# A change to a kernel

A Trainium2 kernel in raw Bass. Each change is traced through the code before it is run; then its result is given, and at the end why.

## The inputs

From the reference program:

~~~python
kernel_name = 'mk_conv_preact_d2_conv_nchw96_10e7d9'
~~~

The reference program's inputs, by name, type and shape:

~~~text
x: float32 [2, 96, 256, 256]
L0_conv_norm1_w: float32 [96]
L0_conv_norm1_b: float32 [96]
L0_conv_wq: float32 [96, 64]
L0_conv_wk: float32 [96, 64]
L0_conv_wv: float32 [96, 96]
L0_conv_wproj: float32 [96, 96]
L0_conv_norm2_w: float32 [96]
L0_conv_norm2_b: float32 [96]
L0_conv_fc1_w: float32 [96, 192]
L0_conv_fc1_b: float32 [192]
L0_conv_dw_w: float32 [192, 1, 5, 5]
L0_conv_dw_b: float32 [192]
L0_conv_fc2_w: float32 [192, 96]
L0_conv_fc2_b: float32 [96]
L1_conv_Wf: float32 [256, 96]
L1_conv_bf: float32 [256]
L1_conv_Wv: float32 [256, 96]
L1_conv_bv: float32 [256]
L1_conv_Wp: float32 [96, 256]
L1_conv_bp: float32 [96]
L1_conv_sim_alpha: float32 [1]
L1_conv_sim_beta: float32 [1]
~~~

## The kernel

This version passes the check below. Parts that the changes do not touch are left out, as marked.

~~~python
from contextlib import ExitStack
import numpy as np
import concourse.bass as bass
from concourse import mybir
F32 = mybir.dt.float32
BF16 = mybir.dt.bfloat16
ALU = mybir.AluOpType
ACT = mybir.ActivationFunctionType
AX = mybir.AxisListType
B, C, H, W = 2, 96, 256, 256
HW = H * W
P = 128
T = 512
GROUP = C // 32
EPS = 1e-5
EPS0 = 1e-5
PS, STEP = 16, 14
# ... lines 18 to 20 left out
QK = HEADS * DQ
VW = 32
MLP = 192
# ... lines 24 to 32 left out
HD = H1 * D1
BS = 32
def constants():
    ident = np.eye(P, dtype=np.float32)
    groups = np.zeros((C, C), np.float32)
    for g in range(0, C, GROUP):
        groups[g:g + GROUP, g:g + GROUP] = 1.0 / GROUP
    centre = (np.eye(C) - np.full((C, C), 1.0 / C)).astype(np.float32)
    mean = np.full((C, C), 1.0 / C, np.float32)
    part, halves = np.arange(P), P // B // (C // GROUP)
    pairs = (part[:, None] // halves == part[None] // halves).astype(np.float32) / halves
    fold = (part[:, None] % (P // B) // halves == np.arange(C)[None] // GROUP).astype(np.float32) / halves
    batch = (part[:, None] // (P // B) == np.arange(B)[None]).astype(np.float32)
    sel = np.zeros((P, C), np.float32)
    sel[::32] = 1.0
    channel, feature = np.arange(P), np.arange(HD)
    same = (channel[:, None] // D1 == channel[None] // D1).astype(np.float32)
# ... lines 50 to 56 stand in the diff
    return (t - m + unroll) // unroll
def after(eng, s, per, t, k=0):
    v = t * per + k
    if not isinstance(v, int) or v > 0:
        eng.wait_ge(s, v)
def pipeline(eng, n, unroll, ahead, behind, step, peel=1, tail=0):
    first, start = -ahead, max(behind, peel)
# ... lines 64 to 66 left out
    for t in range(first, start):
# ... lines 68 to 76 left out
def stage_stats(nc, e, tag):
    N = 4096
    CH = B * C * HW // (P * N)
    SUB = N // T
    with ExitStack() as ctx:
        def sb(name, shape):
            return ctx.enter_context(nc.sbuf_tensor(f"{tag}_{name}", shape, F32))
        xin = sb("xin", [P, 2, N])
        moments = sb("moments", [P, CH * SUB * 6])
        pairs, fold, batch = sb("pairs", [P, P]), sb("fold", [P, C]), sb("batch", [P, B])
        mv = sb("mv", [P, 2])
        diff, spread = sb("diff", [P, 1]), sb("spread", [P, 1])
        both = sb("both", [P, 2, B])
# ... lines 90 to 95 left out
        summed = ctx.enter_context(nc.semaphore(f"{tag}_summed"))
# ... lines 97 to 100 left out
        def _(sp):
# ... lines 102 to 106 left out
            for t, name in ((pairs, "c_pairs"), (fold, "c_fold"), (batch, "c_batch")):
                sp.dma_start(t[:], e.aps[name]).then_inc(consts, 16)
        @block.vector
        def _(dve):
            dve.nop().then_inc(used, 2)
            with dve.Fori(0, CH // 2) as i:
                for k in range(2):
                    dve.wait_ge(loaded[k], 16 * i + 16)
                    for s in range(SUB):
                        last = nc.vector.bn_stats(
                            moments[:, bass.ds(((2 * i + k) * SUB + s) * 6, 6)], xin[:, k, s * T:(s + 1) * T])
                    last.then_inc(used, 1)
# ... lines 119 to 125 left out
            nc.vector.tensor_tensor(spread[:], spread[:], mv[:, 1:2], ALU.add).then_inc(done, 1)
            dve.wait_ge(consts, 3 * 16)
            nc.vector.tensor_scalar(both[:, 0], batch[:], mv[:, 0:1], None, ALU.mult).then_inc(done, 1)
            dve.wait_ge(done, 4)
            nc.vector.tensor_scalar(both[:, 1], batch[:], spread[:], None, ALU.mult).then_inc(done, 1)
# ... lines 131 to 138 left out
        def _(pe):
            pe.wait_ge(consts, 3 * 16)
            pe.wait_ge(done, 1)
            nc.tensor.matmul(pm[:, 0, 0:1], pairs[:], mv[:, 0:1], start=True, stop=True).then_inc(summed, 1)
# ... lines 143 to 149 left out
def stage_affine(nc, e, gain, shift, tag):
    NT = HW // T
    with ExitStack() as ctx:
        def sb(name, shape):
            return ctx.enter_context(nc.sbuf_tensor(f"{tag}_{name}", shape, F32))
# ... lines 155 to 162 left out
        summed = ctx.enter_context(nc.semaphore(f"{tag}_summed"))
        block = ctx.enter_context(nc.Block())
        @block.vector
        def _(dve):
# ... lines 167 to 175 left out
            nc.vector.tensor_tensor(spread[:], spread[:], mv[:, :, 1], ALU.add).then_inc(done, 1)
# ... lines 177 to 182 left out
        def _(pe):
            pe.wait_ge(done, 2)
            nc.tensor.matmul(pm[:, 0, 0:B], e.groups[:], mv[:, :, 0], start=True, stop=True).then_inc(summed, 1)
            pe.wait_ge(done, 6)
            nc.tensor.matmul(pm[:, 1, 0:B], e.groups[:], spread[:], start=True, stop=True).then_inc(summed, 1)
# ... lines 188 to 191 left out
def stage_norm1(nc, e):
    U = 2
    NT = 4
    N = NT * T
    CH = HW // N
    LAG = 1
    with ExitStack() as ctx:
        def sb(name, shape):
            return ctx.enter_context(nc.sbuf_tensor(f"n1_{name}", shape, F32))
# ... lines 201 to 207 left out
        pv = ctx.enter_context(nc.psum_tensor("n1_pv", [C, NT, T], F32))
        loaded = [sem(f"loaded{m}") for m in range(U)]
        stored = [sem(f"stored{m}") for m in range(U)]
        prep, prepmm = sem("prep"), sem("prepmm")
        centred, squared, varied, logged, inverted, normed = (
            sem(n) for n in ("centred", "squared", "varied", "logged", "inverted", "normed"))
# ... lines 214 to 238 left out
        def _(pe):
            for b in range(B):
                nc.tensor.matmul(pv[:, b, 0:1], e.centre[:], e.shift0[:, b:b + 1], start=True, stop=True).then_inc(prepmm, 1)
            pe.wait_ge(prep, B + B)
            for b in range(B):
                def centre(g, m, s):
# ... lines 245 to 248 left out
                def vary(g, m, s):
                    after(pe, squared, NT, g, s + 1)
                    after(pe, logged, NT, g - 1, s + 1)
                    nc.tensor.matmul(pv[:, s, :], e.mean[:], sq[:, s, :], start=True, stop=True).then_inc(varied, 1)
# ... lines 253 to 256 left out
        def _(act):
            act.preload_act_table_set("natural_log_exp_and_others")
            act.wait_ge(prep, B + B)
            for b in range(B):
# ... lines 261 to 264 left out
                def invert(g, m, s):
                    after(act, varied, NT, g, s + 1)
                    after(act, normed, NT, g - 1, s + 1)
                    nc.scalar.activation(rstd[:, s, :], pv[:, s, :], ACT.Ln, bias=e.eps[0:C, :]).then_inc(logged, 1)
                    after(act, logged, NT, g, s + 1)
                    nc.scalar.activation(rstd[:, s, :], rstd[:, s, :], ACT.Exp, scale=-0.5).then_inc(inverted, 1)
# ... lines 271 to 274 left out
        def _(dve):
            for b in range(B):
                nc.vector.tensor_scalar(wc[:, b, :], e.centre[:], e.gain0[:, b:b + 1], None, ALU.mult).then_inc(prep, 1)
            dve.wait_ge(prepmm, B)
            for b in range(B):
                nc.vector.tensor_copy(bc[:, b:b + 1], pv[:, b, 0:1]).then_inc(prep, 1)
            dve.wait_ge(prep, B + B)
            for b in range(B):
                g0 = b * CH
                def step(t, m, has):
# ... lines 285 to 289 left out
                    for s in range(NT):
                        after(dve, inverted, NT, g, s + 1)
                        nc.vector.scalar_tensor_tensor(
                            out=yout[:, m, s * T:(s + 1) * T], in0=pc[:, s, :], scalar=bc[:, b:b + 1],
                            in1=rstd[:, s, :], op0=ALU.add, op1=ALU.mult).then_inc(normed, 1)
                pipeline(dve, CH, U, 0, U, step)
def stage_attend(nc, e):
    NP = NSTRIP * NSTRIP
    NW = NSTRIP
    TOK = PS * PS
# ... lines 300 to 304 left out
    with ExitStack() as ctx:
        ctx.enter_context(nc.cleanup_on_exit())
        def sb(name, shape, dt=F32):
            return ctx.enter_context(nc.sbuf_tensor(f"at_{name}", shape, dt))
# ... lines 309 to 316 left out
        w_in = sb("w_in", [C, 2 * QK + C])
# ... lines 318 to 332 left out
        psS = ctx.enter_context(nc.psum_tensor("at_psS", [P, 2, T], F32))
        psT = ctx.enter_context(nc.psum_tensor("at_psT", [P, 2, 2, T], F32))
        psO = ctx.enter_context(nc.psum_tensor("at_psO", [P, T], F32))
        psM = ctx.enter_context(nc.psum_tensor("at_psM", [P, T], F32))
# ... lines 337 to 375 left out
        def _(pe):
# ... lines 377 to 379 left out
            def s_unit(t, m, u):
                b, nt, hp = u // 4, u // 2 % 2, u % 2
                after(pe, s_max, 8, t, u - 1)
                for h in (2 * hp, 2 * hp + 1):
                    mm = nc.tensor.matmul(psS[:, u % 2, (h % 2) * TOK:(h % 2 + 1) * TOK],
# ... lines 385 to 387 left out
            def t_unit(t, m, u):
                b, hp = u // 2, u % 2
                after(pe, t_exp, 4, t, u - 1)
                for h in (2 * hp, 2 * hp + 1):
                    for kt in range(2):
                        mm = nc.tensor.matmul(psT[:, u % 2, h % 2, kt * TOK:(kt + 1) * TOK],
# ... lines 394 to 396 left out
            def pv(t, m, b):
# ... lines 398 to 401 left out
                for kt in range(2):
                    for h in range(HEADS):
                        mm = nc.tensor.matmul(psO[h * VW:(h + 1) * VW, b * TOK:(b + 1) * TOK],
# ... lines 405 to 408 left out
            def step(t, m, has):
# ... lines 410 to 441 left out
                if has(t + 2):
                    after(pe, qk_hi, 1, t + 2, 1)
                    after(pe, qk_rest, 1, t + 2, 1)
                    for g in range(4):
                        mm = nc.tensor.matmul(psM[:, g * P:(g + 1) * P], xw[:, n % 2, g * P:(g + 1) * P],
# ... lines 447 to 586 left out
        def _(pool):
# ... lines 588 to 605 left out
            def stage(i, j):
# ... lines 607 to 609 left out
                for b in range(B):
                    last = nc.gpsimd.tensor_copy(
# ... lines 612 to 614 left out
            def split(p):
                part = one(parts, p % 2)
                after(pool, qk_rest, 1, p, 1)
                after(pool, qk_lo, 1, p)
                nc.gpsimd.tensor_copy(part[:, 1, :], rest[:]).then_inc(qk_mid, 1)
                after(pool, qk_mid, 1, p, 1)
                nc.gpsimd.tensor_tensor(part[:, 2, :], rest[:], part[:, 1, :], ALU.subtract).then_inc(qk_lo, 1)
# ... lines 622 to 644 left out
            def finish(i, part):
# ... lines 646 to 653 left out
                if part == 1:
# ... lines 655 to 665 left out
                    else:
                        for b in range(B):
                            top = mine[:, b * PS:b * PS + n, :]
                            last = nc.gpsimd.tensor_tensor(top, top, theirs[:, (b + 1) * PS - n:(b + 1) * PS, :], ALU.add)
                        last.then_inc(fin, 1)
                if part == 2:
# ... lines 672 to 675 left out
                    else:
                        for b in range(B):
                            for r in range(0, n, 2):
                                top = mine[:, b * PS + r:b * PS + r + 2, :]
                                last = nc.gpsimd.tensor_tensor(top, top, half[:].unsqueeze(1).to_broadcast([C, 2, W]), ALU.mult)
# ... lines 681 to 739 left out
def stage_expand(nc, e):
    U = 2
    NT = 4
    RW = 4
    HB = RW * W
    N = B * HB
    CH = H // RW
    MA = P
    MB = MLP - MA
    RT = T // W
    Q = P // NT
    NH = NT + B
    with ExitStack() as ctx:
        def sb(name, shape, dt=F32):
            return ctx.enter_context(nc.sbuf_tensor(f"ex_{name}", shape, dt))
# ... lines 755 to 763 left out
        sel = sb("sel", [P, C])
# ... lines 765 to 769 left out
        pv = ctx.enter_context(nc.psum_tensor("ex_pv", [P, T], F32))
        pr = ctx.enter_context(nc.psum_tensor("ex_pr", [C, 2, T], F32))
        ph = ctx.enter_context(nc.psum_tensor("ex_ph", [P, 2, T], F32))
        w_in, prep, prep_mm = sem("w_in"), sem("prep"), sem("prep_mm")
# ... lines 774 to 776 left out
        summed, joined, centred, squared, varied, logged, inverted, spread, normed, h_mm, h_act = (
# ... lines 778 to 828 left out
        def _(pe):
# ... lines 830 to 834 left out
            for h in range(2):
                mm = nc.tensor.matmul(pv[h * MB:(h + 1) * MB, 1:2], w1[:, MA:MLP], vecs[:, 1:2], start=True, stop=True)
# ... lines 837 to 843 left out
            def hidden_b(t, o, b):
                k = 3 * b + 2
                after(pe, h_act, NH, t, k - 1)
                for h in range(2):
                    s = 2 * b + h
                    mm = nc.tensor.matmul(ph[h * MB:(h + 1) * MB, k % 2, :], w1c[:, MA:MLP], yt[:, o, s * T:(s + 1) * T],
                                          start=True, stop=True)
                mm.then_inc(h_mm, 1)
            def centre(t, n, s):
# ... lines 853 to 855 left out
            def share(t, p):
# ... lines 857 to 859 left out
                for s in (2 * p, 2 * p + 1):
                    mm = nc.tensor.matmul(pr[:, s % 2, :], sel[s * Q:(s + 1) * Q, :], rstd[s * Q:(s + 1) * Q, :], start=True, stop=True)
                mm.then_inc(spread, 1)
            def step(t, m, has):
                n, o = (m + 1) % U, (m - 1) % U
                if has(t):
                    after(pe, squared, NT, t, NT)
                    after(pe, logged, 1, t)
                    for s in range(NT):
                        mm = nc.tensor.matmul(pv[s * Q:(s + 1) * Q, :], e.mean[:, 0:Q], sq[:, s, :], start=True, stop=True)
# ... lines 870 to 920 left out
        def _(dve):
# ... lines 922 to 930 left out
            def step(t, m, has):
# ... lines 932 to 941 left out
                if has(t):
                    for s in range(NT):
# ... lines 944 to 946 left out
                        nc.vector.scalar_tensor_tensor(
                            out=yt[:, m, s * T:(s + 1) * T].rearrange("c (s q) -> c q s", s=PH),
                            in0=tin[:, m, s * T:(s + 1) * T].rearrange("c (q s) -> c q s", s=PH), scalar=e.shift0[:, s // 2:s // 2 + 1],
                            in1=pr[:, s % 2, :].rearrange("c (q s) -> c q s", s=PH), op0=ALU.add, op1=ALU.mult).then_inc(normed, 1)
            pipeline(dve, CH, U, 1, 0, step)
def stage_conv(nc, e):
# ... lines 953 to 955 left out
    JN = NS // JG
    NO = B * (WB + 1)
    Q0 = RS - 1 - PAD
    with ExitStack() as ctx:
        def sb(name, shape, dt=F32):
            return ctx.enter_context(nc.sbuf_tensor(f"cv_{name}", shape, dt))
# ... lines 962 to 992 left out
        ps = ctx.enter_context(nc.psum_tensor("cv_ps", [P, 2, JG, T], F32))
# ... lines 994 to 1023 left out
        def _(pe):
            def step(t, m, has):
# ... lines 1026 to 1028 left out
                for sh in range(2):
                    for j in range(JG):
                        mm = nc.tensor.matmul(ps[:, m % 2, j, 0:JN * NO].rearrange("p (k b o) -> p (k b) o", k=JN, b=B),
# ... lines 1032 to 1034 left out
                mm.then_inc(c_mm, 1)
# ... lines 1036 to 1054 left out
        def _(dve):
            HP = P // 2
            def step(t, m, has):
# ... lines 1058 to 1062 left out
                for h in range(2):
                    rows = slice(h * HP, (h + 1) * HP)
                    nc.vector.tensor_tensor(z[rows, m].rearrange("p k b w -> p (k b) w"),
                                            d[rows, m % 2].rearrange("p j (q o) -> p (j q) o", o=WB + 1)[:, :, h:h + WB],
                                            hin[rows, m, :, :, 1:1 + WB].rearrange("p k b w -> p (k b) w"), ALU.add).then_inc(added, 1)
            pipeline(dve, MLP, U, 0, U, step)
def stage_contract(nc, e):
    U = 4
    NT = 4
    RW = 4
    HB = RW * W
    N = B * HB
# ... lines 1075 to 1077 left out
    with ExitStack() as ctx:
        def sb(name, shape, dt=F32):
            return ctx.enter_context(nc.sbuf_tensor(f"ct_{name}", shape, dt))
# ... lines 1081 to 1087 left out
        ps = ctx.enter_context(nc.psum_tensor("ct_ps", [C, NT, T], F32))
        w_in, prep = sem("w_in"), sem("prep")
# ... lines 1090 to 1105 left out
        def _(sp):
            sp.dma_start(w2[:], e.aps["L0_conv_fc2_w"].rearrange("(g c) n -> c g n", g=G)).then_inc(w_in, 16)
            sp.dma_start(b2[:], column(e.aps["L0_conv_fc2_b"])).then_inc(w_in, 16)
            for t in range(-U, CH + 1):
# ... lines 1110 to 1119 left out
                if 0 <= t - 1:
                    o = (m - 1) % U
                    after(sp, done, NT, t)
                    for r0, rows, row, k in pieces(t - 1):
                        here, there = slice(r0 * W, (r0 + rows) * W), slice(row * W, (row + rows) * W)
# ... lines 1125 to 1128 left out
        def _(pe):
            pe.wait_ge(w_in, 32)
            def step(t, m, has):
                pe.wait_ge(loaded[m], arrived(t, m, G + 1))
                for s in range(NT):
                    after(pe, done, NT, t - 1, s + 1)
                    for k in range(G):
                        mm = nc.tensor.matmul(ps[:, s, :], w2[:, k, :], zin[:, m, k, :, s, :],
                                              start=(k == 0), stop=(k == G - 1))
                    mm.then_inc(f_mm, 1)
            pipeline(pe, CH, U, 0, 0, step, tail=U)
        @block.scalar
        def _(act):
            act.wait_ge(prep, 1)
# ... lines 1143 to 1148 left out
        def _(dve):
            dve.wait_ge(w_in, 32)
            nc.vector.tensor_scalar(shift[:], e.shift0[:], b2[:], None, ALU.add).then_inc(prep, 1)
            def step(t, m, has):
# ... lines 1153 to 1157 left out
                for s in range(NT):
                    row = slice(s * W, (s + 1) * W)
                    after(dve, f_mm, NT, t, s + 1)
                    nc.vector.tensor_tensor(out[:, m, :, row].rearrange("c b (i s) -> c b i s", s=PH),
                                            ps[:, s, :].rearrange("c (s b i) -> c b i s", s=PH, b=B),
                                            uin[:, m, :, row].rearrange("c b (i s) -> c b i s", s=PH), ALU.add).then_inc(done, 1)
# ... lines 1164 to 1169 left out
def stage_cluster(nc, e):
    U = 2
    N = BS * BS
    NB = (H // BS) * (W // BS)
    PR = W // BS
    Q = 4
    NQ = N // Q
    HM = H1 * NC1
    F = HD // P
    K1 = C + 1
# ... lines 1180 to 1184 left out
    with ExitStack() as ctx:
        def sb(name, shape, dt=F32):
            return ctx.enter_context(nc.sbuf_tensor(f"cl_{name}", shape, dt))
# ... lines 1188 to 1191 left out
        wfc, wvc = sb("wfc", [P, F, K1]), sb("wvc", [P, F, K1])
        wpo = sb("wpo", [C, HD])
        wft, wvt = sb("wft", [K1, HD]), sb("wvt", [K1, HD])
        wpt = sb("wpt", [P, F, C])
        bp = sb("bp", [C, 1])
        same = sb("same", [P, P])
        headc = sb("headc", [P, F, HM])
        first = sb("first", [P, 2 * Q * H1, NC1])
# ... lines 1200 to 1205 stand in the diff
        fc, vc, vcb = (sb(n, [P, U, F, NC1]) for n in ("fc", "vc", "vcb"))
        fcs, n2c, rcn, cn = (sb(n, [P, F * NC1]) for n in ("fcs", "n2c", "rcn", "cn"))
        cnbd = sb("cnbd", [P, F, HM])
        dsb = sb("dsb", [K1, HM])
        gt = sb("gt", [P, U, Q * 2, K1])
        rn, cos = sb("rn", [P, NQ]), sb("cos", [P, NQ])
        z = sb("z", [P, U, NQ])
        sel, sel1, seln = (sb(n, [P, 2 * Q * H1]) for n in ("sel", "sel1", "seln"))
        best, lead = sb("best", [P, 2 * Q * H1]), sb("lead", [P, 2 * Q * H1])
        nwt, nwt2 = sb("nwt", [P, F * NC1]), sb("nwt2", [P, F * NC1])
        win = sb("win", [P, 2 * Q * H1, NC1])
# ... lines 1217 to 1227 stand in the diff
        ps_gt = pb("ps_gt", [P, 4, P])
        ps_o = pb("ps_o", [C, 2, T])
        ps_s = pb("ps_s", [P, T])
# ... lines 1231 to 1237 stand in the diff
        @block.sync
        def _(sp):
            loads = ((wfc[:, :, 0:C], a["L1_conv_Wf"].rearrange("(f c) k -> c f k", f=F)),
                     (wvc[:, :, 0:C], a["L1_conv_Wv"].rearrange("(f c) k -> c f k", f=F)),
# ... lines 1242 to 1248 stand in the diff
                sp.dma_start(d, s).then_inc(w_in, 16)
            for b in range(B):
                def step(t, m, has):
                    s = t + b * (H // BS)
                    if has(t + 1):
                        if has(t - 1) or b:
# ... lines 1255 to 1258 left out
                    if has(t):
                        after(sp, S["o_done"], 2 * PR, s, 2 * PR)
                        sp.dma_start(e.out[b][:, bass.ds(t * (BS * W), BS * W)],
                                     xs[:, m].rearrange("c r w -> c (r w)")).then_inc(x_out[m], 16)
                pipeline(sp, H // BS, 2, 1, 1, step)
            for m in range(2):
                sp.wait_ge(x_out[m], 16 * B * (H // BS) // 2)
        def project(t, u):
# ... lines 1267 to 1280 stand in the diff
                    w, f, h = project(gi, u)
                    if u >= 2:
                        after(pe, S["pooled"], UN, gi, u - 1)
                    else:
                        after(pe, S["pooled"], UN, gi, u - 1)
                    nc.tensor.matmul(ps_p[:, u % 2, :], w[:, f * P:(f + 1) * P], g[:, m, h * T:(h + 1) * T],
                                     start=True, stop=True).then_inc(S["p_mm"], 1)
                def turn(gi, m, r):
                    after(pe, S["gt_sb"], 2, gi, r)
                    for k in range(4):
                        mm = nc.tensor.transpose(ps_gt[:, k, 0:K1], g[:, m, (4 * r + k) * P:(4 * r + k + 1) * P],
                                                 e.ident[0:K1, 0:K1])
                    mm.then_inc(S["gt_mm"], 1)
                def step(t, m, has):
                    i = t + g0
                    A, Bk, Ck = has(t + 1), has(t), has(t - 1)
                    n = (m + 1) % U
                    if A:
# ... lines 1299 to 1305 stand in the diff
                        after(pe, S["zs"], 2, i - 1, 2)
                        after(pe, S["sc_sb"], 1, i - 1)
                        for k in range(2):
                            mm = nc.tensor.transpose(ps_st[:, 0, k * P:(k + 1) * P], z[:, n, k * P:(k + 1) * P], e.ident[:])
                        mm.then_inc(S["st_mm"], 1)
                    if A:
# ... lines 1312 to 1314 left out
                    if A:
                        unit(i + 1, n, 2)
                    if Bk:
                        after(pe, S["cos_sb"], 1, i)
                        for f in range(F):
                            for q in range(Q):
                                nc.tensor.matmul(ps_dn[q * HM:(q + 1) * HM, 0, :], headc[:, f, :], fsq[:, m, f, q * NQ:(q + 1) * NQ],
                                                 start=(f == 0), stop=(f == F - 1), skip_group_check=True)
                    if Bk:
                        after(pe, S["cnbd_sb"], 1, i, 1)
                        for f in range(F):
                            mm = nc.tensor.matmul(ps_s[0:K1, 0:HM], wfc[:, f, :], cnbd[:, f, :], start=(f == 0), stop=(f == F - 1))
                        mm.then_inc(S["d_mm"], 1)
                    if A:
                        unit(i + 1, n, 3)
                    if Bk:
                        after(pe, S["d_sb"], 1, i, 1)
                        for q in range(Q):
                            mm = nc.tensor.matmul(ps_dn[q * HM:(q + 1) * HM, 1, :], dsb[:], g[:, m, q * NQ:(q + 1) * NQ],
                                                  start=True, stop=True, skip_group_check=True)
                        mm.then_inc(S["dn_mm"], 1)
                        turn(i, m, 1)
                    if Ck:
                        after(pe, S["simm_sb"], 1, i - 1, 1)
                        for k in range(2):
                            mm = nc.tensor.transpose(ps_st[:, 1, k * P:(k + 1) * P], simm[:, k, :], e.ident[:])
                        mm.then_inc(S["sc_mm"], 1)
# ... lines 1342 to 1369 stand in the diff
                    if Ck:
                        after(pe, S["nums"], 2, i - 1, 2)
                        for f in range(F):
                            mm = nc.tensor.matmul(ps_s[0:HM, 0:C], num[:, f, :], wpt[:, f, :], start=(f == 0), stop=(f == F - 1))
                        mm.then_inc(S["gg_mm"], 1)
# ... lines 1375 to 1394 stand in the diff
                    par = ((t // PR) % 2) if isinstance(t, int) else (t // PR) % 2
                    act.wait_ge(x_in, (t // PR) * 16 + (16 + 16 * (H // BS) * b))
                    src = xs[:, bass.ds(par, 1), :, bass.ds((t % PR) * BS, BS)]
                    nc.scalar.activation(g[0:C, m].rearrange("c (o r w) -> c o r w", o=1, w=BS), src, ACT.Identity,
                                         bias=e.shift1[:, b:b + 1], scale=e.gain1[:, b:b + 1]).then_inc(S["g_sb"], 1)
# ... lines 1400 to 1403 left out
                def turned(gi, m, r):
                    after(act, S["gt_mm"], 2, gi, r + 1)
                    nc.scalar.copy(gt[:, m, 4 * r:4 * r + 4, :], ps_gt[:, :, 0:K1]).then_inc(S["gt_sb"], 1)
                def step(t, m, has):
                    i = t + g0
                    A, Bk, Ck = has(t + 1), has(t), has(t - 1)
                    n = (m + 1) % U
                    if A:
                        after(act, S["dn_mm"], 1, i - 1, 1)
                        square(i + 1, n, 0)
                    if Bk:
                        after(act, S["c2_max"], 1, i, 1)
                        nc.scalar.activation(rcn[:], n2c[:], ACT.Ln, scale=SC).then_inc(S["logged"], 1)
                        after(act, S["logged"], 2, i, 1)
                        nc.scalar.activation(rcn[:], rcn[:], ACT.Exp, bias=lnsc[:], scale=-0.5).then_inc(S["rcn_sb"], 1)
                    if A:
                        square(i + 1, n, 1)
                    if Ck:
                        after(act, S["m1"], 1, i - 1, 1)
                        nc.scalar.activation(sel[:], best[:], ACT.Exp, scale=-1.0).then_inc(S["e_sb"], 1)
                    if Bk:
                        turned(i, m, 0)
                    if A:
                        square(i + 1, n, 2)
                    if Bk:
                        after(act, S["d_mm"], 1, i, 1)
                        nc.scalar.copy(dsb[:], ps_s[0:K1, 0:HM]).then_inc(S["d_sb"], 1)
                    if A:
# ... lines 1432 to 1434 left out
                    if Ck:
                        after(act, S["sc_mm"], 1, i - 1, 1)
                        nc.scalar.copy(simc[:], ps_st[:, 1, :]).then_inc(S["sc_sb"], 1)
                    if Bk:
                        after(act, S["n_max"], 1, i, 1)
                        nc.scalar.activation(rn[:], rn[:], ACT.Ln, scale=SC).then_inc(S["logged"], 1)
                        after(act, S["logged"], 2, i, 2)
# ... lines 1442 to 1451 stand in the diff
                    if Ck:
                        after(act, S["gg_mm"], 1, i - 1, 1)
# ... lines 1454 to 1475 stand in the diff
                    w, f, h = project(gi, u)
                    if u < 4:
                        after(dve, S["f_sq"], 4, gi, u + 1)
                    after(dve, S["p_mm"], UN, gi, u + 1)
                    dst = fc if u < 4 else vc
                    nc.vector.tensor_reduce(dst[:, m, f, 2 * h:2 * h + 2],
                                            ps_p[:, u % 2, :].rearrange("p (r k c) -> p k r c", k=2, c=BS // 2),
                                            AX.XY, ALU.max).then_inc(S["pooled"], 1)
                def step(t, m, has):
                    i = t + g0
                    A, Bk, Ck = has(t + 1), has(t), has(t - 1)
                    n = (m + 1) % U
                    if Bk:
                        after(dve, S["c2_mm"], 1, i, 1)
                        nc.vector.tensor_scalar(n2c[:], ps_s[:, 0:F * NC1], TINY, None, ALU.max).then_inc(S["c2_max"], 1)
                    if A:
                        pool_max(i + 1, n, 0)
                    if Ck:
# ... lines 1494 to 1496 left out
                        bb = best[:].unsqueeze(2).to_broadcast([P, 2 * Q * H1, NC1])
# ... lines 1498 to 1500 left out
                    if A:
                        pool_max(i + 1, n, 1)
                    if Bk:
# ... lines 1504 to 1509 left out
                        nc.vector.scalar_tensor_tensor(out=nwt[:], in0=nwt2[:], scalar=1.5, in1=rcn[:],
                                                       op0=ALU.add, op1=ALU.mult).then_inc(S["newton"], 1)
# ... lines 1512 to 1515 left out
                        for f in range(F):
                            last = nc.vector.tensor_tensor(cnbd[:, f].rearrange("p (h m) -> p h m", m=NC1),
                                                           headc[:, f].rearrange("p (h m) -> p h m", m=NC1),
                                                           cnv[:, f].unsqueeze(1).to_broadcast([P, H1, NC1]), ALU.mult)
                        last.then_inc(S["cnbd_sb"], 1)
                    if Ck:
                        after(dve, S["won"], 3, i - 1, 1)
                        nc.vector.tensor_tensor(win[:], win[:], first[:], ALU.mult).then_inc(S["won"], 1)
# ... lines 1524 to 1526 left out
                        nc.vector.tensor_scalar(sel1[:], sel[:], 1.0, None, ALU.add).then_inc(S["e1_sb"], 1)
                        after(dve, S["won"], 3, i - 1, 3)
                        nc.vector.tensor_tensor(mask[:], win[:], lead[:].unsqueeze(2).to_broadcast([P, 2 * Q * H1, NC1]),
# ... lines 1530 to 1534 left out
                        nc.vector.tensor_tensor(simm[:].rearrange("p a (g m) -> p (a g) m", m=NC1), mask[:],
                                                seln[:].unsqueeze(2).to_broadcast([P, 2 * Q * H1, NC1]),
                                                ALU.mult).then_inc(S["simm_sb"], 1)
                    if A:
                        pool_max(i + 1, n, 2)
                    if A:
                        pool_max(i + 1, n, 3)
                    if A:
# ... lines 1543 to 1549 left out
                        nc.vector.tensor_scalar(rn[:], ps_dn[:, 0, :], TINY, None, ALU.max).then_inc(S["n_max"], 1)
                    if Bk:
                        after(dve, S["pooled"], UN, i, UN)
                        nc.vector.tensor_copy(vcb[:, m], vc[:, m])
                    if A:
                        pool_max(i + 1, n, 4)
# ... lines 1556 to 1568 stand in the diff
                            last = nc.vector.tensor_tensor(num[:, f].rearrange("p (h m) -> p h m", m=NC1),
                                                           ps_s[:, f * HM:(f + 1) * HM].rearrange("p (h m) -> p h m", m=NC1),
                                                           vcb[:, n, f].unsqueeze(1).to_broadcast([P, H1, NC1]), ALU.add)
                        last.then_inc(S["nums"], 1)
                        after(dve, S["nums"], 2, i - 1, 1)
                        nc.vector.tensor_tensor(num[:], num[:], headc[:], ALU.mult).then_inc(S["nums"], 1)
                    if A:
                        pool_max(i + 1, n, 6)
                    if Bk:
                        after(dve, S["cos_sb"], 1, i, 1)
                        nc.vector.tensor_scalar(cos[:], cos[:], alpha[:], beta[:], ALU.mult, ALU.add).then_inc(S["zs"], 1)
                        after(dve, S["zs"], 2, i, 1)
                        nc.vector.tensor_scalar(z[:, m], cos[:], ZMAX, ZMIN, ALU.min, ALU.max).then_inc(S["zs"], 1)
                    if A:
                        pool_max(i + 1, n, 7)
                    if Ck:
                        tt = t - 1
                        for h in range(2):
                            after(dve, S["o_mm"], 2, i - 1, h + 1)
                            xv = xs[:, bass.ds((tt // PR) % 2, 1), h * HP:(h + 1) * HP, bass.ds((tt % PR) * BS, BS)]
                            nc.vector.scalar_tensor_tensor(out=xv, in0=ps_o[:, h, :].rearrange("c (o r w) -> c o r w", o=1, w=BS),
                                                           scalar=bp[:], in1=xv, op0=ALU.add, op1=ALU.add).then_inc(S["o_done"], 1)
                pipeline(dve, NB, U, 1, 1, step)
def build(nc, aps, out):
# ... lines 1593 to 1605 left out
    with ExitStack() as ctx:
        def sb(name, shape, dt=F32):
            return ctx.enter_context(nc.sbuf_tensor(name, shape, dt))
        e.groups = sb("groups", [C, C])
        e.centre = sb("centre", [C, C])
        e.mean = sb("mean", [C, C])
        e.ident = sb("ident", [P, P])
# ... lines 1613 to 1617 left out
        with nc.Block() as block:
            @block.sync
            def _(sp):
                for t, name in ((e.groups, "c_groups"), (e.centre, "c_centre"), (e.mean, "c_mean"), (e.ident, "c_ident")):
# ... lines 1622 to 1639 left out
def kernel(**inputs):
# ... lines 1641 to 1643 left out
    arrays = {name: np.ascontiguousarray(inputs[name]) for name in _INS}
# ... lines 1645 to 1651 left out
~~~

## The check

Each version is built for the chip and then run in the instruction-level simulator with its race detector on. The run must end, and the outputs must be finite and agree with the reference within bounds. A version can fail by a data race, a semaphore race, a deadlock, NaN or inf, wrong values, a read of memory that it has not written, or a refusal by the build. The simulator fills memory that was never written with NaN and refuses most reads of bytes that still belong to an earlier tile.

## Change 1, to the kernel above

~~~diff
--- before.py
+++ after.py
@@ -50,7 +50,7 @@
     headc = (feature[:, None] // D1 == np.arange(H1 * NC1)[None] // NC1).astype(np.float32)
     headc = np.ascontiguousarray(headc.reshape(HD // P, P, -1).transpose(1, 0, 2))
     first = np.broadcast_to(np.arange(NC1, 0, -1, dtype=np.float32), (P, 64, NC1)).copy()
-    return dict(c_sel=sel, c_pairs=pairs, c_fold=fold, c_batch=batch, c_same=same, c_headc=headc, c_first=first, c_ident=ident, c_groups=groups, c_centre=centre, c_mean=mean)
+    return dict(c_sel=sel, c_stack=np.tile(np.eye(32, dtype=np.float32), (P // 32, 1)), c_pairs=pairs, c_fold=fold, c_batch=batch, c_same=same, c_headc=headc, c_first=first, c_ident=ident, c_groups=groups, c_centre=centre, c_mean=mean)
 class Env:
     pass
 def stack_count(t, m, unroll):
@@ -1200,6 +1200,7 @@
         alpha, beta = sb("alpha", [P, 1]), sb("beta", [P, 1])
         lnsc = sb("lnsc", [P, 1])
         onesb = sb("onesb", [P, 1], BF16)
+        stack = sb("stack", [P, HM])
         xs = sb("xs", [C, 2, BS, W])
         g = sb("g", [K1, U, N])
         fsq = sb("fsq", [P, U, F, N])
@@ -1217,11 +1218,11 @@
         mask = sb("mask", [P, 2 * Q * H1, NC1], BF16)
         simm = sb("simm", [P, 2, P])
         simc = sb("simc", [P, NQ])
-        agg = sb("agg", [HM, K1 + 1])
+        agg = sb("agg", [P, K1 + 1])
         cnt, rc = sb("cnt", [HM, 1]), sb("rc", [HM, 1])
-        aggt = sb("aggt", [K1, HM])
+        aggt = sb("aggt", [K1, HM + 1])
         num = sb("num", [P, F, HM])
-        gbd = sb("gbd", [P, Q, C])
+        gg = sb("gg", [P, C])
         ps_p = pb("ps_p", [P, 2, T])
         ps_dn = pb("ps_dn", [P, 2, NQ])
         ps_st = pb("ps_st", [P, 2, NQ])
@@ -1231,7 +1232,7 @@
         w_in, prep, prep_mm, x_in, x_out = sem("w_in"), sem("prep"), sem("prep_mm"), sem("x_in"), [sem(f"x_out{m}") for m in range(2)]
         names = ("newton zs g_sb p_mm f_sq pooled c2_mm c2_max rcn_sb cn_sb cnbd_sb fcs_sb d_mm d_sb gt_mm gt_sb dn_mm n_max n_rn cos_sb "
                  "e_sb e1_sb sim_sb st_mm m1 won m5 simm_sb sc_mm sc_sb agg_mm agg_sb cnt_sb rc_sb at_mm at_sb av_mm nums "
-                 "gg_mm gbd_sb o_mm o_done logged").split()
+                 "gg_mm gg_sb o_mm o_done logged").split()
         S = {n: sem(n) for n in names}
         a = e.aps
         block = ctx.enter_context(nc.Block())
@@ -1242,7 +1243,7 @@
                      *((w[:, f, C:C + 1], column(a[name][f * P:(f + 1) * P])) for f in range(F)
                        for w, name in ((wfc, "L1_conv_bf"), (wvc, "L1_conv_bv"))),
                      (wpo[:], a["L1_conv_Wp"]), (bp[:], column(a["L1_conv_bp"])),
-                     (same[:], a["c_same"]), (headc[:], a["c_headc"]), (first[:], a["c_first"]),
+                     (same[:], a["c_same"]), (headc[:], a["c_headc"]), (stack[:], a["c_stack"]), (first[:], a["c_first"]),
                      (alpha[:], a["L1_conv_sim_alpha"].rearrange("(o n) -> o n", o=1).to_broadcast([P, 1])),
                      (beta[:], a["L1_conv_sim_beta"].rearrange("(o n) -> o n", o=1).to_broadcast([P, 1])))
             for d, s in loads:
@@ -1267,14 +1268,14 @@
             return (wft if u < 4 else wvt), u // 2 % 2, u % 2
         @block.tensor
         def _(pe):
-            pe.wait_ge(w_in, 13 * 16)
+            pe.wait_ge(w_in, 14 * 16)
             for w in (wfc, wvc):
                 for f in range(F):
                     nc.tensor.transpose(ps_gt[0:K1, (w is wvc) * 2 + f, :], w[:, f, :], e.ident[:])
             for f in range(F):
                 mm = nc.tensor.transpose(ps_s[:, f * C:(f + 1) * C], wpo[:, f * P:(f + 1) * P], e.ident[0:C, 0:C])
             mm.then_inc(prep_mm, 1)
-            pe.wait_ge(prep, 7)
+            pe.wait_ge(prep, 6)
             for b in range(B):
                 g0 = b * NB
                 def unit(gi, m, u):
@@ -1299,7 +1300,7 @@
                         after(pe, S["g_sb"], 1, i + 1, 1)
                         unit(i + 1, n, 0)
                     if Bk:
-                        after(pe, S["gbd_sb"], 1, i - 1)
+                        after(pe, S["gg_sb"], 1, i - 1)
                         after(pe, S["fcs_sb"], 1, i, 1)
                         nc.tensor.matmul(ps_s[:, 0:F * NC1], same[:], fcs[:], start=True, stop=True).then_inc(S["c2_mm"], 1)
                     if Ck:
@@ -1342,28 +1343,31 @@
                         if Bk:
                             after(pe, S["d_sb"], 1, i, 1)
                         else:
-                            after(pe, S["gbd_sb"], 1, i - 1)
+                            after(pe, S["gg_sb"], 1, i - 1)
                         after(pe, S["gt_sb"], 2, i - 1, 2)
                         for k in range(2 * Q):
-                            nc.tensor.matmul(ps_s[0:HM, 0:K1], simm[:, k % 2, k // 2 * HM:(k // 2 + 1) * HM], gt[:, n, k, :],
-                                             start=(k == 0), stop=(k == 2 * Q - 1))
+                            part = slice(k % Q * HM, (k % Q + 1) * HM)
+                            nc.tensor.matmul(ps_s[part, 0:K1], simm[:, k % 2, k // 2 * HM:(k // 2 + 1) * HM], gt[:, n, k, :],
+                                             start=(k < Q), stop=(k >= Q), skip_group_check=True)
                         mk = mask[:].rearrange("p (a h) m -> p a (h m)", a=2 * Q)
                         for k in range(2 * Q):
-                            mm = nc.tensor.matmul(ps_s[0:HM, K1:K1 + 1], mk[:, (k % 2) * Q + k // 2, :], onesb[:],
-                                                  start=(k == 0), stop=(k == 2 * Q - 1))
+                            part = slice(k % Q * HM, (k % Q + 1) * HM)
+                            mm = nc.tensor.matmul(ps_s[part, K1:K1 + 1], mk[:, (k % 2) * Q + k // 2, :], onesb[:],
+                                                  start=(k < Q), stop=(k >= Q), skip_group_check=True)
                         mm.then_inc(S["agg_mm"], 1)
                     if A:
                         unit(i + 1, n, 4)
                     if Ck:
                         after(pe, S["agg_sb"], 1, i - 1, 1)
                         pe.nop().then_inc(e.passed, 1)
-                        nc.tensor.transpose(ps_s[0:K1, 0:HM], agg[:, 0:K1], e.ident[0:HM, 0:HM]).then_inc(S["at_mm"], 1)
+                        nc.tensor.matmul(ps_s[0:K1, 0:HM], agg[:, 0:K1], stack[:], start=True, stop=True)
+                        nc.tensor.matmul(ps_s[0:HM, HM:HM + 1], stack[:], agg[:, K1:K1 + 1], start=True, stop=True).then_inc(S["at_mm"], 1)
                     if A:
                         unit(i + 1, n, 5)
                     if Ck:
                         after(pe, S["at_sb"], 1, i - 1, 1)
                         for f in range(F):
-                            mm = nc.tensor.matmul(ps_s[:, f * HM:(f + 1) * HM], wvt[:, f * P:(f + 1) * P], aggt[:], start=True, stop=True)
+                            mm = nc.tensor.matmul(ps_s[:, f * HM:(f + 1) * HM], wvt[:, f * P:(f + 1) * P], aggt[:, 0:HM], start=True, stop=True)
                         mm.then_inc(S["av_mm"], 1)
                     if A:
                         unit(i + 1, n, 6)
@@ -1375,20 +1379,19 @@
                     if A:
                         unit(i + 1, n, 7)
                     if Ck:
-                        after(pe, S["gbd_sb"], 1, i - 1, 1)
+                        after(pe, S["gg_sb"], 1, i - 1, 1)
                         after(pe, S["sc_sb"], 1, i - 1, 1)
-                        for q in range(Q):
-                            if q % 2 == 0:
-                                after(pe, S["o_done"], 2, i - 1, q // 2 - 1)
-                            mm = nc.tensor.matmul(ps_o[:, q // 2, q % 2 * NQ:(q % 2 + 1) * NQ], gbd[:, q, :], simc[:],
-                                                  start=True, stop=True)
+                        after(pe, S["o_done"], 2, i - 1)
+                        for q in (0, 2, 1, 3):
+                            mm = nc.tensor.matmul(ps_o[:, q // 2, q % 2 * NQ:(q % 2 + 1) * NQ], gg[q * HM:(q + 1) * HM, :],
+                                                  simc[q * HM:(q + 1) * HM, :], start=True, stop=True)
                             if q % 2:
                                 mm.then_inc(S["o_mm"], 1)
                 pipeline(pe, NB, U, 1, 1, step, peel=2)
         @block.scalar
         def _(act):
             act.preload_act_table_set("natural_log_exp_and_others")
-            act.wait_ge(prep, 7)
+            act.wait_ge(prep, 6)
             for b in range(B):
                 g0 = b * NB
                 def stage(t, gi, m):
@@ -1442,10 +1445,10 @@
                         nc.scalar.activation(rn[:], rn[:], ACT.Exp, bias=lnsc[:], scale=-0.5).then_inc(S["n_rn"], 1)
                     if Ck:
                         after(act, S["agg_mm"], 1, i - 1, 1)
-                        nc.scalar.copy(agg[:], ps_s[0:HM, 0:K1 + 1]).then_inc(S["agg_sb"], 1)
+                        nc.scalar.copy(agg[:], ps_s[:, 0:K1 + 1]).then_inc(S["agg_sb"], 1)
                     if Ck:
                         after(act, S["at_mm"], 1, i - 1, 1)
-                        nc.scalar.copy(aggt[:], ps_s[0:K1, 0:HM]).then_inc(S["at_sb"], 1)
+                        nc.scalar.copy(aggt[:], ps_s[0:K1, 0:HM + 1]).then_inc(S["at_sb"], 1)
                     if has(t + 2):
                         after(act, S["gt_mm"], 2, i, 2)
                         stage(t + 2, i + 2, m)
@@ -1454,22 +1457,21 @@
                         after(act, S["rc_sb"], 1, i - 1, 1)
                         after(act, S["o_mm"], 2, i - 1)
                         for q in range(Q):
-                            last = nc.scalar.activation(gbd[q * HM:(q + 1) * HM, q, :], ps_s[0:HM, 0:C], ACT.Copy, scale=rc[:])
-                        last.then_inc(S["gbd_sb"], 1)
+                            last = nc.scalar.activation(gg[q * HM:(q + 1) * HM, :], ps_s[0:HM, 0:C], ACT.Copy, scale=rc[:])
+                        last.then_inc(S["gg_sb"], 1)
                 pipeline(act, NB, U, 2, 1, step)
         @block.vector
         def _(dve):
             for x in (g[C:K1], ):
                 nc.vector.memset(x, 1.0).then_inc(prep, 1)
             nc.vector.memset(onesb[:], 1.0).then_inc(prep, 1)
-            nc.vector.memset(gbd[:], 0.0).then_inc(prep, 1)
             nc.vector.memset(lnsc[:], float(0.5 * np.log(SC))).then_inc(prep, 1)
-            dve.wait_ge(w_in, 13 * 16)
+            dve.wait_ge(w_in, 14 * 16)
             dve.wait_ge(prep_mm, 1)
             nc.vector.tensor_copy(wft[:].rearrange("k (f c) -> k f c", f=F), ps_gt[0:K1, 0:2, :]).then_inc(prep, 1)
             nc.vector.tensor_copy(wvt[:].rearrange("k (f c) -> k f c", f=F), ps_gt[0:K1, 2:4, :]).then_inc(prep, 1)
             nc.vector.tensor_copy(wpt[:].rearrange("c f k -> c (f k)"), ps_s[:, 0:F * C]).then_inc(prep, 1)
-            dve.wait_ge(prep, 7)
+            dve.wait_ge(prep, 6)
             for b in range(B):
                 g0 = b * NB
                 def pool_max(gi, m, u):
@@ -1556,13 +1558,13 @@
                     if Bk:
                         after(dve, S["n_rn"], 1, i, 1)
                         nc.vector.tensor_tensor(cos[:], ps_dn[:, 1, :], rn[:], ALU.mult).then_inc(S["cos_sb"], 1)
+                    if A:
+                        pool_max(i + 1, n, 5)
                     if Ck:
-                        after(dve, S["agg_sb"], 1, i - 1, 1)
-                        nc.vector.tensor_scalar(cnt[:], agg[:, K1:K1 + 1], 1.0, None, ALU.add).then_inc(S["cnt_sb"], 1)
+                        after(dve, S["at_sb"], 1, i - 1, 1)
+                        nc.vector.tensor_scalar(cnt[:], aggt[0:HM, HM:HM + 1], 1.0, None, ALU.add).then_inc(S["cnt_sb"], 1)
                         after(dve, S["cnt_sb"], 1, i - 1, 1)
                         nc.vector.reciprocal(rc[:], cnt[:]).then_inc(S["rc_sb"], 1)
-                    if A:
-                        pool_max(i + 1, n, 5)
                     if Ck:
                         after(dve, S["av_mm"], 1, i - 1, 1)
                         for f in range(F):
~~~

### Trace

**Step 1, the hunks.**
- `constants()`: adds `c_stack`, four 32×32 identities stacked, shape (128, 32).
- Buffers: adds `stack` [P, HM]. `agg` grows to P partitions, `aggt` to HM+1 columns. `gbd` [P, Q, C] becomes `gg` [P, C].
- Semaphores: `gbd_sb` becomes `gg_sb`. One load is added, and `w_in` waits go from 13 to 14.
- `prep` waits go from 7 to 6, with a memset removed.
- PE: aggregate and count matmuls spread over four partition slices of `ps_s`. The transpose becomes two matmuls with `stack`. The value matmuls read `aggt[:, 0:HM]`. Output matmuls take 32-row slices into `ps_o`, in order 0, 2, 1, 3.
- ACT: wider `agg` and `aggt` copies; `gg` is written.
- DVE: the count comes from `aggt` after `at_sb`; `pool_max 5` moves ahead of it.

**Step 2, sizes.** `first` has 64 groups and is loaded into [P, 2*Q*H1, NC1], so H1 = 8 with Q = 4. `stack` is 32 wide in `c_stack`, so HM = 32, NC1 = 4 and K1 = 97. Then 4·HM = 128 and `part` covers partitions 0, 32, 64, 96. Per partition `gbd` frees 1536 B, while `gg`, `stack` and the extra `aggt` column need 384 + 128 + 4 B, so space shrinks.

**Step 3, start-up counts.** Loads: two weights, four bias columns (F = 2), `wpo`, `bp`, `same`, `headc`, `first`, `alpha`, `beta` make 13; `stack` makes 14. Both waits say 14·16. `prep` increments: `g[C:K1]`, `onesb`, `lnsc`, `wft`, `wvt`, `wpt` make 6, and all three engines wait for 6. Registration of `c_stack` among the inputs lies in left-out lines of `kernel`. PE reads `stack` only after `w_in` is full.

**Step 4, aggregation.** Do the starts destroy one another? k = 0..3 start in quadrants 0..3 with columns 0:97; k = 4..7 add into the same quadrants with start False. The Trainium skill's PSUM page says a first matmul clears bits over its bank and the quadrants it writes, so k = 1 leaves quadrant 0 alone. Quadrant j holds k = j plus k = j+4. The count matmuls then start anew per quadrant on column 97; bits are cleared but the finished data in 0:97 stay, and no later matmul adds to those columns. `agg_mm` rises on the last, and matmuls complete in order. ACT then copies `ps_s[:, 0:98]`, every element of which has been written.

**Step 5, earlier contents of `ps_s`.** Partitions 32..127 are now overwritten too. With Bk the wait `d_sb` covers ACT's `dsb` copy; the DVE read of `ps_s[:, 0:F * NC1]` precedes `cnbd_sb`, on which `d_mm` waits. Without Bk, `gg_sb` at i-1 covers the last ACT read, and that block's DVE reads lie behind `nums`, awaited before `gg_mm`. Ordered.

**Step 6, folding.** `agg[:, 0:K1]` as stationary [128, 97] with `stack` [128, 32] gives [97, 32], the sum over four quadrants, transposed. `stack` with `agg[:, 97:98]` gives [32, 1] at `ps_s[0:32, 32:33]`. The second start clears bits in quadrant 0 only, not data. Both follow `agg_sb`.

Does `aggt[:]` from `ps_s[0:K1, 0:HM + 1]` read unwritten bytes? Column 32 on partitions 32..96 was not written by these two. It was written by the aggregate matmuls (columns 0:97 in each quadrant), so it is stale but finite. Cleared bits do not remove data. Those elements have no reader: the value matmuls take `aggt[:, 0:HM]`, and the count takes `aggt[0:HM, HM:HM + 1]`.

**Step 7, reuse of `aggt`, `agg`, `rc`.** DVE is a new reader of `aggt`. ACT's next write comes after its own `after(act, S["rc_sb"], 1, i - 1, 1)`; the reciprocal waits on `cnt_sb`, so the read is done. PE's read is covered by the `gg_mm` wait. The next `agg` copy follows `at_mm`. DVE's new write of `rc` follows `at_sb` of a later ACT instruction than the previous `gg` activations. Closed.

**Step 8, can the moved pool lock up?** `pool_max(i+1, 5)` needs unit 5, which PE issues after its `agg_sb` wait. ACT reaches the `agg` copy after `n_max`, given earlier by DVE, and `agg_mm`. PE's `simm_sb` is also earlier in DVE order. Unit 5 needs pooled through unit 3. ACT copies `aggt`, stages, then waits for `rc_sb`; DVE after pool 5 needs only `at_sb`. PE's value matmuls need `at_sb`, then DVE gets `av_mm`. Unit 6 needs pools 0..4. No cycle, at t = -1 (only A) or the tail (only Ck) either.

**Step 9, `gg`.** ACT writes four 32-partition slices after `o_mm` ≥ 2(i-1), so previous output matmuls have finished reading. PE waits for `gg_sb` = i. No zero blocks are needed, because each output uses only its own 32 rows of `gg` and `simc`; the dropped memset has no remaining reader. The result equals the old block product.

**Step 10, output matmuls.** `after(pe, S["o_done"], 2, i - 1)` waits for both halves of the previous block, a stronger wait than before. Order 0 (bank 0, columns 0:256), 2 (bank 1), 1 (bank 0, 256:512), 3 (bank 1). `o_mm` first rises at q = 1, when bank 0 is complete; DVE reads bank 0 while q = 3 writes bank 1. Second rise at q = 3. Row starts 0, 32, 64, 96 are legal.

Can two row tiles meet in one bank? q = 0 uses rows 0..31 and q = 1 rows 32..63, both into bank 0, with no wait between. The TensorE page says matmuls on distinct row groups run concurrently with starts about 4 ns apart, and the PSUM page says different row tiles may not write one bank × quadrant at once. Putting q = 2 between spaces them by a few ns, not by a whole 256-column stream. On silicon this is a real collision risk. The columns are disjoint, so no bytes overlap; whether the check models concurrent row tiles within TensorE's own in-order queue, the printed text does not say.

**Step 11, weighing.** Counts, values, written bytes and cross-engine order close. The riskiest new access is q = 1 writing bank 0 behind q = 0; no line separates them beyond queue order. For the rest the riskiest is the `aggt` column read, closed by `rc_sb`. A pass is the likelier forecast, with a PSUM bank conflict as the alternative.

Verdict before the run: it passes the check (chance of passing: 66 in 100).

### Result

The version failed with a data race.

~~~text
PsumBankConflict: PSUM bank conflict (core 0): PE WRITE(cl_ps_o) and the earlier PE WRITE(cl_ps_o) both use PSUM bank 5, partitions 0-31, and nothing orders them: the earlier instruction is PE instruction #23427 and engine PE is only synchronized with PE instructions through #23425. PSUM collision: two Tensor Engine matmuls from different row tiles (stationary operands at SBUF partitions 0 and 32, tiling mode 32x128) write the same PSUM bank quadrant (partitions 0-95 and 0-95) without ordering. The PE array runs different row tiles of one tiling mode concurrently; on trn2 this is NRT error 1004 (PSUM_COLLISION) at 4 or more fp32 columns per matmul and silently wrong sums at 1-2 columns.
Prior Instruction I-10456 :  PE Matmult wait:S[cl_sc_sb]>=1 out=[dt.float32@cl_ps_o_set:[[1024, 96], [1, 256]]] in=[dt.float32@cl_simc_set:[[256, 32], [1, 256]], dt.float32@cl_gg_set:[[96, 32], [1, 96]]] start_tensor_calc=True stop_tensor_calc=True tile_size=(32, 128) tile_position=(0, 0) 
Current Instruction I-10458 :  PE Matmult out=[dt.float32@cl_ps_o_set+256:[[1024, 96], [1, 256]]] in=[dt.float32@cl_simc_set+8192:[[256, 32], [1, 256]], dt.float32@cl_gg_set+3072:[[96, 32], [1, 96]]] start_tensor_calc=True stop_tensor_calc=True tile_size=(32, 128) tile_position=(32, 0)  update:S[cl_o_mm]++1
~~~

## Trying a fix

Step 10 found it: PE instruction #23427 is q = 0 (rows 0, `ps_o` bank 5); the current write is q = 1 (rows 32, `cl_ps_o_set+256`), and PE is synchronized only through #23425. q = 2 and q = 3 repeat the slip in the other bank.

~~~diff
--- before.py
+++ after.py
@@ -1233,5 +1233,5 @@
         names = ("newton zs g_sb p_mm f_sq pooled c2_mm c2_max rcn_sb cn_sb cnbd_sb fcs_sb d_mm d_sb gt_mm gt_sb dn_mm n_max n_rn cos_sb "
                  "e_sb e1_sb sim_sb st_mm m1 won m5 simm_sb sc_mm sc_sb agg_mm agg_sb cnt_sb rc_sb at_mm at_sb av_mm nums "
-                 "gg_mm gg_sb o_mm o_done logged").split()
+                 "gg_mm gg_sb o_even o_mm o_done logged").split()
         S = {n: sem(n) for n in names}
         a = e.aps
@@ -1384,8 +1384,12 @@
                         after(pe, S["o_done"], 2, i - 1)
                         for q in (0, 2, 1, 3):
+                            if q == 1:
+                                after(pe, S["o_even"], 2, i - 1, 2)
                             mm = nc.tensor.matmul(ps_o[:, q // 2, q % 2 * NQ:(q % 2 + 1) * NQ], gg[q * HM:(q + 1) * HM, :],
                                                   simc[q * HM:(q + 1) * HM, :], start=True, stop=True)
                             if q % 2:
                                 mm.then_inc(S["o_mm"], 1)
+                            else:
+                                mm.then_inc(S["o_even"], 1)
                 pipeline(pe, NB, U, 1, 1, step, peel=2)
         @block.scalar
~~~

Both even matmuls raise `o_even`, and q = 1 waits for 2i, so q = 0 and q = 2 have finished before either odd matmul writes their banks. The next block's increments follow that wait, and its q = 0 waits for `o_done`, so no uncounted increment races. The wait names only matmuls already issued, so it cannot lock up. One more semaphore is needed. A fault in later blocks, hidden by this early stop, is the main risk. Chance of passing: 85 in 100.

The patched version passed the check.

The run confirms that the `o_even` wait before q = 1 closes the reported conflict, with no later fault in the check; the patched version was not run on a chip. It cures the fault. It gives up the overlap of q = 1 with q = 2, which lie in different banks; q = 1 alone needs only q = 0. The same wait also puts q = 3 behind q = 2, and the 32-row slices of `gg` stay.

## Why change 1 failed

The deciding rule is in the message and the Trainium skill's PSUM page: software must order writes from different row tiles of one tiling mode into one bank × quadrant, and disjoint columns do not help.

The starting kernel's `gbd[:, q, :]` with `simc[:]` used all 128 rows, one row tile.

A chip would be harmed: that page and the message give error 1004 at four or more columns, and 256 are written here (not run).

The trace in hindsight. Step 10 found the exact pair and the rule, then left the case open: "whether the check models concurrent row tiles within TensorE's own in-order queue, the printed text does not say". Step 11 turned that into a pass, although it also stated that "no line separates them beyond queue order". What was given too little weight was the page cited in step 10 itself, which measures two TensorE writes from different row tiles as PSUM_COLLISION. The result reports this bank conflict as a data race, which the printed failure list does name.

"The columns are disjoint, so no bytes overlap" was true but no defence. Step 9's remark that no zero blocks are needed holds for values, and the patched version passes without them; yet dropping the full-row product is what made separate row tiles, and with them the need for a wait.

To carry over. When a change slices a matmul's contraction rows into row tiles, such as the 32-row pieces here, list for each piece its start row, its output bank and its quadrants. Two row tiles of one tiling mode with different start rows that write one bank and quadrant need a wait or an explicit drain between them, however disjoint their columns.
